# A change to a kernel

A Trainium2 kernel in raw Bass. Each change is traced through the code before it is run; then its result is given, and at the end why.

## The inputs

From the reference program:

~~~python
kernel_name = 'mk_seq_postln_d2_jaxref_r4_bc5e17'
~~~

The reference program's inputs, by name, type and shape:

~~~text
L0_attn_data: float32 [4, 512, 1024]
L0_attn_weight: float32 [1024, 1024]
L0_attn_mask: int32 [1024, 1024]
L0_ffn_gate_codes: int32 [2752, 1024]
L0_ffn_gate_scales: float32 [2752, 16]
L0_ffn_up_codes: int32 [2752, 1024]
L0_ffn_up_scales: float32 [2752, 16]
L0_ffn_down_codes: int32 [1024, 2752]
L0_ffn_down_scales: float32 [1024, 43]
L1_attn_wq: float32 [1024, 1024]
L1_attn_wk: float32 [1024, 1024]
L1_attn_wv: float32 [1024, 1024]
L1_attn_wo: float32 [1024, 1024]
L1_ffn_W: float32 [1024, 1024]
L1_ffn_b: float32 [1024]
L1_ffn_Wq: float32 [256, 1024]
L1_ffn_Wk: float32 [256, 1024]
L1_ffn_A: float32 [8, 16, 1024]
L1_ffn_Bm: float32 [8, 1024, 16]
~~~

## The kernel

This version passes the check below. Parts that the changes do not touch are left out, as marked.

~~~python
import numpy as np
import concourse.bass as bass
from concourse import mybir
from contextlib import ExitStack
F32 = mybir.dt.float32
F32R = mybir.dt.float32r
I32 = mybir.dt.int32
BF16 = mybir.dt.bfloat16
ALU = mybir.AluOpType
ACT = mybir.ActivationFunctionType
AX = mybir.AxisListType
P = 128
T, D = 2048, 1024
BATCH, SEQ = 4, 512
TILES = T // P
KT = D // P
BANK = 512
BLK = 32
I_FFN = 2752
CH = -(-I_FFN // P)
NF4_BLOCK = 64
HEADS, HD = 32, 32
GROUPS = 8
QK_GROUPS = 4
EXPERTS, DK, RANK = 8, 32, 16
EPS = 1e-5
SLOTS = 2
MASKED = -1e30
HI, LO = 0, 1
PASSES = ((LO, HI), (HI, LO), (HI, HI))
def one(ap):
    return ap.rearrange("a p n -> p (a n)")
class LayerNorm:
    STEPS = 15
    def __init__(self, nc, ctx, tag, sum_ready, seen, base=SLOTS, slots=2, in_place=False):
        sb = lambda name, shape, dt=F32: ctx.enter_context(nc.sbuf_tensor(f"{tag}_{name}", shape, dt))
        sem = lambda name: ctx.enter_context(nc.semaphore(f"{tag}_{name}"))
        self.nc = nc
        self.x = None if in_place else sb("x", [P, slots, D])
        self.stats = sb("stats", [P, slots, 2, 6])
        self.mv = sb("mv", [P, slots, 2])
        self.small = sb("small", [P, slots, 8])
        self.sum_ready, self.base = sum_ready, base
        self.steps = sem("steps")
        self.seen = seen
        self.x_ready = sem("x_ready")
# ... lines 47 to 71 left out
    def scalar(self, act, n, s, r, x_free=None, free_at=0):
        a, sm = self.nc.scalar, self.small[:, s, :]
        act.wait_ge(self.steps, (n + 1) * self.STEPS)
        if x_free is not None:
            act.wait_ge(x_free, free_at)
        a.activation(r if self.x is None else self.x[:, s, :], r, ACT.Identity, bias=sm[:, 4:5], scale=sm[:, 2:3]).then_inc(self.x_ready, 1)
class WeightSplit:
    def __init__(self, nc, ctx, tag, weight, w):
        sem = lambda name: ctx.enter_context(nc.semaphore(f"{tag}_{name}"))
        self.nc, self.weight, self.w = nc, weight, w
        self.raw = ctx.enter_context(nc.sbuf_tensor(f"{tag}_raw", [P, weight.shape[2]], F32))
        self.loaded, self.hi_ready, self.lo_ready = sem("loaded"), sem("hi_ready"), sem("lo_ready")
    def part(self, comp, k):
        return self.w[:, comp, bass.ds(k, 1), :].rearrange("p a n -> p (a n)")
    def sync(self, sp, k, first=False):
        if not first:
            sp.wait_ge(self.lo_ready, k)
        sp.dma_start(self.raw[:], one(self.weight[bass.ds(k, 1)])).then_inc(self.loaded, 16)
    def scalar(self, act, k):
        act.wait_ge(self.loaded, k * 16 + 16)
        self.nc.scalar.copy(self.part(HI, k), self.raw[:]).then_inc(self.hi_ready, 1)
    def vector(self, dve, k):
        dve.wait_ge(self.hi_ready, k + 1)
        self.nc.vector.tensor_tensor(self.part(LO, k), self.raw[:], self.part(HI, k).bitcast(F32),
                                     ALU.subtract).then_inc(self.lo_ready, 1)
def linear_ln(nc, tag, acts, resid, out, seen, weight=None, mask=None, w=None, side=None):
    with ExitStack() as ctx:
        sb = lambda name, shape, dt=F32: ctx.enter_context(nc.sbuf_tensor(f"{tag}_{name}", shape, dt))
        sem = lambda name: ctx.enter_context(nc.semaphore(f"{tag}_{name}"))
# ... lines 101 to 103 left out
        ps = ctx.enter_context(nc.psum_tensor(f"{tag}_ps", [P, 2, D], F32))
# ... lines 105 to 128 left out
        with nc.Block() as block:
# ... lines 130 to 177 left out
            def _(act):
                def split_hi(n, s, loads):
                    act.wait_ge(a_loaded[s], loads * 16)
                    act.wait_ge(y_ready, n + 1)
                    nc.scalar.copy(a[:, s, HI, :], a_raw[:, s, :]).then_inc(a_hi, 1)
                split_hi(0, 0, 1)
                split_hi(1, 1, 1)
                if mask is not None:
                    for k in range(KT):
                        act.wait_ge(w_masked, k + 1)
                        nc.scalar.copy(w[:, HI, k, :], w_raw[:, k % RAW, :]).then_inc(w_hi, 1)
                with act.Fori(0, TILES // 2 - 1) as j:
                    if side is not None:
                        side.scalar(act, j)
                    for s in range(2):
                        split_hi(j * 2 + 2 + s, s, j + 2)
                        ln.scalar(act, j * 2 + s, s, r[:, s, :], stored[s], j * 16 + 16)
                if side is not None:
                    side.scalar(act, KT - 1)
                for s in range(2):
                    ln.scalar(act, TILES - 2 + s, s, r[:, s, :], stored[s], TILES // 2 * 16)
            @block.vector
            def _(dve):
                v = nc.vector
                dve.sem_inc(sum_ready, SLOTS)
# ... lines 203 to 218 left out
                def weight_lo(k):
                    dve.wait_ge(w_hi, k + 1)
                    v.tensor_tensor(w[:, LO, k, :], w_raw[:, k % RAW, :], w[:, HI, k, :].bitcast(F32),
                                    ALU.subtract).then_inc(w_lo, 1)
                def split_lo(n, s):
                    dve.wait_ge(a_hi, n + 1)
                    v.tensor_tensor(a[:, s, LO, :], a_raw[:, s, :], a[:, s, HI, :].bitcast(F32),
                                    ALU.subtract).then_inc(a_lo, 1)
                def finish(n, s, loads):
                    dve.wait_ge(r_loaded[s], loads * 16)
                    dve.wait_ge(y_ready, n + SLOTS + 1)
                    v.tensor_tensor(r[:, s, :], ps[:, s, :], r[:, s, :], ALU.add).then_inc(sum_ready, 1)
# ... lines 231 to 254 left out
            def _(pe):
                pe.sem_inc(y_ready, SLOTS)
# ... lines 257 to 259 left out
                def products(s, h, kt):
                    for wa, wb in PASSES:
                        mm = nc.tensor.matmul(ps[:, s, h * BANK:(h + 1) * BANK], a[:, s, wa, kt * P:(kt + 1) * P],
# ... lines 263 to 266 left out
                def tile(n, s):
                    pe.wait_ge(a_lo, n + 1)
                    pe.wait_ge(sum_ready, n + 1)
                    for h in range(2):
                        for kt in range(KT):
                            mm = products(s, h, kt)
                    mm.then_inc(y_ready, 1)
                if mask is not None:
# ... lines 275 to 278 left out
                    for kt in range(KT):
# ... lines 280 to 282 left out
                        for s in range(2):
                            for h in range(2):
                                mm = products(s, h, kt)
                            if kt == KT - 1:
                                mm.then_inc(y_ready, 1)
# ... lines 288 to 290 left out
                with pe.Fori(1, TILES // 2) as j:
# ... lines 292 to 298 left out
def nf4_lines():
# ... lines 300 to 315 left out
    below.append(line(6, -1, [-NF4[6], np.float32(-1e-3)]))
    x = np.arange(16) - NF4_ZERO
    value = lambda lines: np.max([[np.float32(np.float64(np.float32(a)) * v + np.float64(np.float32(b))) for v in x]
# ... lines 319 to 370 stand in the diff
        above, below = sb("above", [P, D]), sb("below", [P, D])
        w = sb("w", [P, 2, 2, 2, D], F32R)
        act_g = sb("act_g", [P, 2, BANK])
        prod = sb("prod", [P, 2, BANK])
        ps = ctx.enter_context(nc.psum_tensor("up_ps", [P, 2, BATCH, BANK], F32))
# ... lines 376 to 379 left out
        folded = sem("folded")
        w_hi, w_lo = sem("w_hi"), sem("w_lo")
        down_stored = sem("down_stored")
# ... lines 383 to 388 stand in the diff
        LINES = hi_lines + lo_lines
        shifts = sb("shifts", [P, len(LINES)])
        shifts_set = sem("shifts_set")
        places = [above[:], line[:, 0, :], line[:, 1, :], line[:, 2, :],
                  below[:], line[:, 0, :], line[:, 1, :], line[:, 2, :]]
        def load_code(sp, c, m, slot):
            sp.dma_start(code[:, slot, :], one(codes[m][bass.ds(c, 1)])).then_inc(code_loaded[slot], 16)
        def load_scale(sp, c, m, slot):
            for h in range(2):
                dst = scale[64 * h:64 * h + 64, slot, :]
                if m == DOWN:
                    src = scales[m][bass.ds(c, 1), h, :].to_broadcast([64, D])
                    sp.dma_start(dst, src).then_inc(scale_loaded[slot], 16)
                else:
                    src = scales[m][bass.ds(c, 1), h].to_broadcast([64, KT, P])
                    sp.dma_start(dst.rearrange("p (k i) -> p k i", k=KT), src).then_inc(scale_loaded[slot], 16)
        def uses(k, slot):
            return (k - slot) // 2 + 1 if isinstance(k, int) else None
        with nc.Block() as block:
            @block.sync
            def _(sp):
                def after_unit(c, m, slot, k, c2, m2, load=True):
                    if load:
                        sp.wait_ge(line_ready, k * 8 + 8)
                        load_code(sp, c2, m2, slot)
                    if m == DOWN:
                        sp.wait_ge(folded, k * 8 + 8)
                        sp.dma_start(one(down_w[bass.ds(c, 1)]), scale[:, slot, :]).then_inc(down_stored, 16)
# ... lines 417 to 419 left out
                    if load:
                        load_scale(sp, c2, m2, slot)
                def store(c, tb):
                    sp.wait_ge(prod_ready, c * BATCH + tb + 1 + PS_FREE)
                    sp.dma_start(inter[bass.ds(c, 1), tb].rearrange("a p n -> p (a n)"),
                                 prod[:, tb % 2, :]).then_inc(prod_stored[tb % 2], 16)
                def nxt(c, m):
                    return (c + (m + 2) // 3, (m + 2) % 3)
# ... lines 428 to 433 stand in the diff
                    for tb in range(BATCH):
                        if tb < 3 and units:
                            k = (c + 1) * 3 + tb
                            after_unit(c + 1, tb, (odd + 1 + tb) % 2, k, *nxt(c + 1, tb), load=tb < loads)
                        store(c, tb)
                with sp.Fori(0, CH // 2 - 1) as j:
# ... lines 440 to 446 left out
            def _(act):
                def unit(k, slot):
                    act.wait_ge(centered, k + 1)
                    for i, (a, b) in enumerate(LINES):
# ... lines 451 to 454 left out
                        x = code[:, slot, :].bitcast(F32)
                        func = ACT.Relu if i in (0, 4) else ACT.Identity
                        nc.scalar.activation(places[i], x, func, bias=shifts[:, i:i + 1], scale=a).then_inc(line_ready, 1)
                def silu(c, tb):
                    act.wait_ge(gate_ready, c * BATCH + tb + 1)
                    act.wait_ge(prod_ready, c * BATCH + tb - 1 + PS_FREE)
                    nc.scalar.activation(act_g[:, tb % 2, :], ps[:, GATE, tb, :], ACT.Silu).then_inc(silu_ready, 1)
                def chunk(c, odd, units):
                    for tb in range(BATCH):
                        if tb < 3 and units:
                            unit((c + 1) * 3 + tb, (odd + 1 + tb) % 2)
                        silu(c, tb)
# ... lines 467 to 472 stand in the diff
                chunk(CH - 2, 0, True)
                chunk(CH - 1, 1, False)
            @block.vector
            def _(dve):
# ... lines 477 to 479 left out
                dve.sem_inc(prod_ready, PS_FREE)
                for s in range(2):
                    dve.sem_inc(prod_stored[s], 16)
                def center(k, slot, loads):
                    dve.wait_ge(code_loaded[slot], loads * 16)
                    v.tensor_scalar(code[:, slot, :].bitcast(F32), code[:, slot, :], float(NF4_ZERO), None,
                                    ALU.subtract).then_inc(centered, 1)
                def fold(k, slot, loads):
# ... lines 488 to 495 left out
                    v.tensor_tensor(above[:], above[:], below[:], ALU.subtract).then_inc(folded, 1)
                    dve.wait_ge(folded, k * 8 + 7)
                    dve.wait_ge(scale_loaded[slot], loads * 32)
                    v.tensor_tensor(scale[:, slot, :], above[:], scale[:, slot, :], ALU.mult).then_inc(folded, 1)
                def split(c, m, slot, odd, k):
                    dve.wait_ge(folded, k * 8 + 8)
                    dve.wait_ge(up_ready, c * BATCH + W_FREE - BATCH)
                    v.tensor_copy(w[:, odd, m, HI, :], scale[:, slot, :]).then_inc(w_hi, 1)
                    dve.wait_ge(w_hi, c * 2 + m + 1)
                    v.tensor_tensor(w[:, odd, m, LO, :], scale[:, slot, :], w[:, odd, m, HI, :].bitcast(F32),
                                    ALU.subtract).then_inc(w_lo, 1)
                def unit(c, m, odd, slot, k, loads, next_loads, more=True):
                    fold(k, slot, loads)
                    if more:
                        center(k + 1, 1 - slot, next_loads)
                    if m != DOWN:
                        split(c, m, slot, odd, k)
                def product(c, tb, stores):
                    s = tb % 2
                    dve.wait_ge(silu_ready, c * BATCH + tb + 1)
                    dve.wait_ge(up_ready, c * BATCH + tb + 1 + W_FREE)
                    dve.wait_ge(prod_stored[s], stores * 16)
                    v.tensor_tensor(prod[:, s, :], act_g[:, s, :], ps[:, UP, tb, :], ALU.mult).then_inc(prod_ready, 1)
# ... lines 519 to 524 stand in the diff
                            rest = 3 * odd + 3 + tb
                            unit(c + 1, tb, 1 - odd, rest % 2, half * 6 + rest, half * 3 + rest // 2 + 1,
                                 half * 3 + (rest + 1) // 2 + 1,
                                 more=not (isinstance(c, int) and c == CH - 2 and tb == 2))
                        product(c, tb, half * 4 + 2 * odd + tb // 2 + 1)
                with dve.Fori(0, CH // 2 - 1) as j:
# ... lines 531 to 535 left out
            def _(pe):
                pe.sem_inc(up_ready, W_FREE)
                def chunk(c, odd):
                    pe.wait_ge(w_lo, c * 2 + 2)
                    for tb in range(BATCH):
                        pe.wait_ge(prod_ready, c * BATCH + tb + 1)
                        for m, ready in ((GATE, gate_ready), (UP, up_ready)):
                            for kt in range(KT):
                                for wa, wb in PASSES:
                                    mm = nc.tensor.matmul(ps[:, m, tb, :], w[:, odd, m, wa, kt * P:(kt + 1) * P],
                                                          xT[:, wb, kt, tb * BANK:(tb + 1) * BANK],
# ... lines 547 to 552 stand in the diff
def ffn_down(nc, inter, weight, resid, out, seen):
    with ExitStack() as ctx:
        sb = lambda name, shape, dt=F32: ctx.enter_context(nc.sbuf_tensor(f"down_{name}", shape, dt))
        sem = lambda name: ctx.enter_context(nc.semaphore(f"down_{name}"))
# ... lines 557 to 561 left out
        ps = ctx.enter_context(nc.psum_tensor("down_ps", [P, 4, D], F32))
# ... lines 563 to 574 left out
        def over_k(eng, step, first):
            for k in range(HEAD):
                step(k, k % 2, k // 2, first)
            with eng.Fori(HEAD // 2, CH // 2) as j:
                for s in range(2):
                    step(j * 2 + s, s, j, first)
        with nc.Block() as block:
            @block.sync
            def _(sp):
                def block_of(tb, first):
                    def step(k, s, pair, first):
                        if first:
                            if not (isinstance(k, int) and k < 2):
                                sp.wait_ge(w_lo, k - 1)
                            sp.dma_start(w_raw[:, s, :], one(weight[bass.ds(k, 1)])).then_inc(w_loaded[s], 16)
                        if not (first and isinstance(k, int) and k < 2):
                            sp.wait_ge(a_lo, tb * CH + k - 1)
                        sp.dma_start(a_raw[:, s, :], inter[bass.ds(k, 1), bass.ds(tb, 1)].rearrange("a b p n -> p (a b n)")
# ... lines 593 to 595 left out
                        if isinstance(k, int) and RESID_AT <= k < RESID_AT + 4:
# ... lines 597 to 599 left out
                            sp.dma_start(r[:, t, :], one(resid[bass.ds(tb * 4 + t, 1)])).then_inc(r_loaded[t], 16)
                    over_k(sp, step, first)
                def store(tb, t):
                    sp.wait_ge(ln.x_ready, tb * 4 + t + 1)
                    sp.dma_start(one(out[bass.ds(tb * 4 + t, 1)]), r[:, t, :]).then_inc(stored[t], 16)
# ... lines 605 to 612 left out
            def _(act):
                def block_of(tb, first):
                    def step(k, s, pair, first):
                        if first:
                            act.wait_ge(w_loaded[s], pair * 16 + 16)
                            nc.scalar.copy(w[:, HI, bass.ds(k, 1), :].rearrange("p a n -> p (a n)"), w_raw[:, s, :]).then_inc(w_hi, 1)
                        act.wait_ge(a_loaded[s], (tb * (CH // 2) + pair) * 16 + 16)
                        act.wait_ge(used, tb * CH + k + 1)
                        nc.scalar.copy(a[:, s, HI, :], a_raw[:, s, :]).then_inc(a_hi, 1)
                        if isinstance(k, int) and not first and NORM_AT <= k < NORM_AT + 4:
                            ln.scalar(act, tb * 4 - 4 + k - NORM_AT, k - NORM_AT, r[:, k - NORM_AT, :])
                    over_k(act, step, first)
                block_of(0, True)
                with act.Fori(1, BATCH) as tb:
                    block_of(tb, False)
                for t in range(4):
                    ln.scalar(act, (BATCH - 1) * 4 + t, t, r[:, t, :])
            @block.vector
            def _(dve):
                def add(n, t, loads):
                    dve.wait_ge(r_loaded[t], loads * 16)
                    dve.wait_ge(y_ready, n + 1)
                    nc.vector.tensor_tensor(r[:, t, :], ps[:, t, :], r[:, t, :], ALU.add).then_inc(sum_ready, 1)
                def block_of(tb, first):
                    def step(k, s, pair, first):
                        if first:
# ... lines 639 to 641 left out
                            nc.vector.tensor_tensor(lo, w_raw[:, s, :], hi, ALU.subtract).then_inc(w_lo, 1)
                        dve.wait_ge(a_hi, tb * CH + k + 1)
                        nc.vector.tensor_tensor(a[:, s, LO, :], a_raw[:, s, :], a[:, s, HI, :].bitcast(F32),
                                                ALU.subtract).then_inc(a_lo, 1)
# ... lines 646 to 652 left out
                dve.sem_inc(sum_ready, 4)
                block_of(0, True)
                with dve.Fori(1, BATCH) as tb:
# ... lines 656 to 661 left out
            def _(pe):
                pe.sem_inc(used, SLOTS)
                def products(tb, k, s, start, last, first):
# ... lines 665 to 667 left out
                    for t in range(4):
                        if start:
                            pe.wait_ge(sum_ready, tb * 4 + t + 1)
                        for h in range(2):
                            for wa, wb in PASSES:
                                rhs = w[:, wb, bass.ds(k, 1), h * BANK:(h + 1) * BANK].rearrange("p a n -> p (a n)")
                                mm = nc.tensor.matmul(ps[:, t, h * BANK:(h + 1) * BANK], a[:, s, wa, t * P:(t + 1) * P], rhs,
                                                      start=(start and (wa, wb) == PASSES[0]),
                                                      stop=(last and (wa, wb) == PASSES[-1]))
                        if last and t < 3:
                            mm.then_inc(y_ready, 1)
                    if last:
                        mm.then_inc(y_ready, 1)
                        pe.wait_ge(y_ready, tb * 4 + 4)
                        pe.sem_inc(used, 1)
                    else:
                        mm.then_inc(used, 1)
                def block_of(tb, first):
                    products(tb, 0, 0, True, False, first)
                    products(tb, 1, 1, False, False, first)
                    with pe.Fori(1, CH // 2 - 1) as j:
                        products(tb, j * 2, 0, False, False, first)
                        products(tb, j * 2 + 1, 1, False, False, first)
                    products(tb, CH - 2, 0, False, False, first)
                    products(tb, CH - 1, 1, False, True, first)
# ... lines 693 to 699 stand in the diff
        sem = lambda name: ctx.enter_context(nc.semaphore(f"qk_{name}"))
        w_raw = sb("w_raw", [P, KT * 2 * P])
        w = sb("w", [P, 2, 2, KT, 2, P], F32R)
        table = sb("table", [P, 2, 2, SEQ])
# ... lines 704 to 709 stand in the diff
        turned = sem("turned")
        out_hi, out_lo = sem("out_hi"), sem("out_lo")
        stored = [sem(f"stored{s}") for s in range(2)]
        W_FREE = 2 * BATCH
        PS_FREE = 2 * 6
        T_FREE = 2
        with nc.Block() as block:
# ... lines 717 to 722 stand in the diff
                        sp.wait_ge(w_lo, u + 1)
                        sp.dma_start(w_raw[:], one(weight[bass.ds(u + 1, 1)])).then_inc(w_loaded, 16)
                    for b in range(BATCH):
                        n, s = u * BATCH + b, b % 2
                        sp.wait_ge(out_lo, n * 2 + 2 + T_FREE)
                        for comp in range(2):
                            for ab in range(2):
                                sp.dma_start(out[bass.ds(u, 1), b, :, comp, ab].rearrange("a h j n -> (a h) j n"),
                                             o[:, s, comp, ab, :].bitcast(F32)).then_inc(stored[s], 16)
                with sp.Fori(0, UNITS - 1) as u:
                    unit(u)
                unit(UNITS - 1, last=True)
                for s in range(2):
                    sp.wait_ge(stored[s], (UNITS * BATCH // 2 + 1) * 64)
            @block.scalar
            def _(act):
                def split_hi(u, s):
                    act.wait_ge(w_loaded, u * 16 + 16)
                    act.wait_ge(y_ready, u * BATCH + BATCH)
                    nc.scalar.copy(w[:, s, HI].rearrange("p k a i -> p (k a i)"), w_raw[:]).then_inc(w_hi, 1)
                def outputs(u, b, stores):
                    n, s = u * BATCH + b, b % 2
                    for ab in range(2):
                        act.wait_ge(turned, n * 6 + 3 + 3 * ab + PS_FREE)
                        if ab == 0:
                            act.wait_ge(stored[s], stores * 64)
                        nc.scalar.copy(o[:, s, HI, ab, :], t[:, 2 * ab, :]).then_inc(out_hi, 1)
                def unit(u, s, more=True):
                    for b in range(BATCH):
                        outputs(u, b, u * 2 + b // 2 + 1)
# ... lines 753 to 758 stand in the diff
                unit(UNITS - 2, 0)
                unit(UNITS - 1, 1, more=False)
            @block.vector
            def _(dve):
                v = nc.vector
                def split_lo(u, s):
                    dve.wait_ge(w_hi, u + 1)
                    v.tensor_tensor(w[:, s, LO].rearrange("p k a i -> p (k a i)"), w_raw[:],
                                    w[:, s, HI].rearrange("p k a i -> p (k a i)").bitcast(F32),
                                    ALU.subtract).then_inc(w_lo, 1)
                def rotate(u, b, m):
                    n, s = u * BATCH + b, b % 2
                    dve.wait_ge(y_ready, n + 1 + W_FREE)
                    for ab in range(2):
                        dve.wait_ge(out_lo, n * 2 + ab - 1 + T_FREE)
                        v.tensor_tensor(t[:, 2 * ab, :], ps[:, s, 0, :], table[:, m, ab, :], ALU.mult).then_inc(turned, 1)
                        v.tensor_tensor(t[:, 2 * ab + 1, :], ps[:, s, 1, :], table[:, m, 1 - ab, :], ALU.mult).then_inc(turned, 1)
                        dve.wait_ge(turned, n * 6 + 3 * ab + 2 + PS_FREE)
                        v.tensor_tensor(t[:, 2 * ab, :], t[:, 2 * ab, :], t[:, 2 * ab + 1, :],
                                        ALU.add if ab else ALU.subtract).then_inc(turned, 1)
                    for ab in range(2):
                        dve.wait_ge(out_hi, n * 2 + ab + 1)
                        v.tensor_tensor(o[:, s, LO, ab, :], t[:, 2 * ab, :], o[:, s, HI, ab, :].bitcast(F32),
                                        ALU.subtract).then_inc(out_lo, 1)
                for s in range(2):
# ... lines 784 to 796 stand in the diff
                with dve.Fori(QK_GROUPS // 2, UNITS // 2 - 1) as j:
                    unit(j * 2, 0, 1)
                    unit(j * 2 + 1, 1, 1)
                unit(UNITS - 2, 0, 1)
                unit(UNITS - 1, 1, 1, more=False)
# ... lines 802 to 807 stand in the diff
                        pe.wait_ge(w_lo, u + 1)
                        for b in range(BATCH):
                            n, s = u * BATCH + b, b % 2
                            pe.wait_ge(turned, n * 6 + 6)
                            for ab in range(2):
                                for kt in range(KT):
                                    for wa, wb in PASSES:
                                        mm = nc.tensor.matmul(ps[:, s, ab, :], w[:, slot, wa, kt, ab, :],
                                                              xT[:, wb, kt, b * BANK:(b + 1) * BANK],
                                                              start=(kt == 0 and (wa, wb) == PASSES[0]),
                                                              stop=(kt == KT - 1 and (wa, wb) == PASSES[-1]))
                            mm.then_inc(y_ready, 1)
def project_v(nc, xT, weight, out):
    with ExitStack() as ctx:
        sb = lambda name, shape, dt=F32: ctx.enter_context(nc.sbuf_tensor(f"v_{name}", shape, dt))
        sem = lambda name: ctx.enter_context(nc.semaphore(f"v_{name}"))
# ... lines 824 to 826 left out
        ps = ctx.enter_context(nc.psum_tensor("v_ps", [P, TILES // 2, BANK], F32))
# ... lines 828 to 833 left out
        with nc.Block() as block:
            @block.sync
            def _(sp):
                for half in range(2):
                    for kt in range(0, KT, 2):
                        if half:
                            sp.wait_ge(w_lo, kt + 2)
                        sp.dma_start(w_raw[:, kt:kt + 2, :].rearrange("p k n -> p (k n)"),
                                     weight[half][:, kt * BANK:(kt + 2) * BANK]).then_inc(w_loaded[kt // 2], 16)
                with sp.Fori(0, 2) as half:
                    for n in range(TILES):
                        sp.wait_ge(taken, half * TILES + n + 1 + PS_FREE)
                        sp.dma_start(out[bass.ds(half * 2, 2), n // 4, n % 4].rearrange("u p c -> p u c"),
                                     o[:, n % 2, :].rearrange("p (u c) -> p u c", u=2)).then_inc(stored[n % 2], 16)
                for s in range(2):
                    sp.wait_ge(stored[s], (TILES + 1) * 16)
            @block.scalar
            def _(act):
                def split_hi(half, kt):
                    act.wait_ge(w_loaded[kt // 2], half * 16 + 16)
                    nc.scalar.copy(w[:, half, HI, kt, :], w_raw[:, kt, :]).then_inc(w_hi, 1)
                for half in range(2):
                    for kt in range(KT):
                        split_hi(half, kt)
                with act.Fori(0, 2) as half:
                    for n in range(TILES):
                        act.wait_ge(y_ready, half * TILES + n + 1)
                        act.wait_ge(stored[n % 2], (half * (TILES // 2) + n // 2 + 1) * 16)
                        nc.scalar.copy(o[:, n % 2, :], ps[:, n % (TILES // 2), :]).then_inc(taken, 1)
            @block.vector
            def _(dve):
                dve.sem_inc(taken, PS_FREE)
                for s in range(2):
                    dve.sem_inc(stored[s], 16)
                for half in range(2):
                    for kt in range(KT):
                        dve.wait_ge(w_hi, half * KT + kt + 1)
                        nc.vector.tensor_tensor(w[:, half, LO, kt, :], w_raw[:, kt, :], w[:, half, HI, kt, :].bitcast(F32),
                                                ALU.subtract).then_inc(w_lo, 1)
            @block.tensor
            def _(pe):
                with pe.Fori(0, 2) as half:
                    for group in range(2):
                        for kt in range(KT):
                            pe.wait_ge(w_lo, half * KT + kt + 1)
                            for t in range(TILES // 2):
                                n = group * (TILES // 2) + t
                                if kt == 0:
                                    pe.wait_ge(taken, half * TILES + n + 1)
                                for wa, wb in PASSES:
                                    rhs = w[:, bass.ds(half, 1), wb, kt, :].rearrange("p a n -> p (a n)")
                                    mm = nc.tensor.matmul(ps[:, t, :], xT[:, wa, kt, n * P:(n + 1) * P], rhs,
                                                          start=(kt == 0 and (wa, wb) == PASSES[0]),
                                                          stop=(kt == KT - 1 and (wa, wb) == PASSES[-1]))
                                if kt == KT - 1:
                                    mm.then_inc(y_ready, 1)
def attention(nc, ident, ident_b, above_b, qk, v, out, side, seen):
# ... lines 891 to 900 left out
    with ExitStack() as ctx:
        sb = lambda name, shape, dt=F32: ctx.enter_context(nc.sbuf_tensor(f"at_{name}", shape, dt))
        sem = lambda name: ctx.enter_context(nc.semaphore(f"at_{name}"))
        qk_sb = sb("qk", [P, 2, 2, 2, SEQ], F32R)
# ... lines 905 to 922 left out
        turned = sem("turned")
# ... lines 924 to 933 left out
        with nc.Block() as block:
            @block.sync
            def _(sp):
                def load_pair(n, p, s):
                    sp.wait_ge(s_ready, (n * 8 + 2 * p - 2) * 3 + S_BASE)
                    for m in range(2):
                        src = qk[m, bass.ds(n, 1), 2 * p:2 * p + 2].rearrange("a h c r t -> (a c) r h t")
                        for rows in range(4):
                            comp = rows % 2 if m == 0 else rows // 2
# ... lines 943 to 979 left out
            def _(pool):
                g = nc.gpsimd
                g.memset(vp[:], 0.0).then_inc(zeros_set, 1)
                pool.wait_ge(zeros_set, 1)
                def spread_v(n, gg):
                    if gg == 0:
                        pool.wait_ge(v_loaded, n * 16 + 16)
                    pool.wait_ge(head_done, n * 8 + gg * 4 - 4 + DONE_BASE)
                    pool.sem_inc(seen, 1)
                    g.tensor_copy(spread(gg), vc[:, :, gg * P:(gg + 1) * P].rearrange(
                        "p k (j d) -> p k j d", j=4)).then_inc(vp_ready, 1)
                with pool.Fori(0, NS) as n:
                    for gg in range(2):
                        spread_v(n, gg)
# ... lines 994 to 1079 left out
            def _(pe):
                def scores(n, hh):
                    i, slot = n * 8 + hh, (hh // 2) % 2
# ... lines 1083 to 1138 left out
        def _(pool):
            nc.gpsimd.memset(ident[:], 0.0).then_inc(filled, 1)
            nc.gpsimd.memset(above[:], 0.0).then_inc(filled, 1)
            pool.wait_ge(filled, 2)
            nc.gpsimd.affine_select(out=ident[:], in_=ident[:], compare_op=ALU.not_equal, fill=1.0, base=0,
                                    pattern=[[-1, P]], channel_multiplier=1).then_inc(shaped, 1)
            nc.gpsimd.affine_select(out=above[:], in_=above[:], compare_op=ALU.is_ge, fill=MASKED, base=0,
                                    pattern=[[-1, P]], channel_multiplier=1).then_inc(shaped, 1)
        @block.vector
        def _(dve):
            dve.wait_ge(shaped, 2)
            nc.vector.tensor_copy(ident_b[:], ident[:]).then_inc(ready, 1)
            nc.vector.tensor_copy(above_b[:], above[:]).then_inc(ready, 1)
        @block.tensor
        def _(pe):
            pe.wait_ge(ready, 2)
def ffn_lora(nc, x, w, bias, lora_b, ident, out, seen):
# ... lines 1156 to 1158 left out
    with ExitStack() as ctx:
        sb = lambda name, shape, dt=F32: ctx.enter_context(nc.sbuf_tensor(f"lora_{name}", shape, dt))
        sem = lambda name: ctx.enter_context(nc.semaphore(f"lora_{name}"))
# ... lines 1162 to 1164 left out
        xn = sb("xn", [P, 2, D])
        xT = sb("xT", [P, 2, 2, KT * P], F32R)
# ... lines 1167 to 1180 left out
        x_loaded = [sem(f"x_loaded{s}") for s in range(2)]
# ... lines 1182 to 1192 left out
        with nc.Block() as block:
# ... lines 1194 to 1216 left out
            def _(pool):
                for s in range(2):
                    pool.sem_inc(stored[s], 16)
                pool.wait_ge(bias_loaded, 16)
                with pool.Fori(0, TILES // 2) as j:
                    for s in range(2):
                        pool.wait_ge(x_loaded[s], j * 16 + 16)
                        pool.wait_ge(stored[s], j * 16 + 16)
                        pool.sem_inc(seen, 1)
                        nc.gpsimd.tensor_tensor(r[:, s, :], xn[:, s, :], bias_sb[:], ALU.add).then_inc(r_ready, 1)
            @block.scalar
            def _(act):
                a = nc.scalar
                act.sem_inc(ln.x_ready, X_BASE)
                def split_x(n, s):
                    act.wait_ge(x_turned, n + 1)
                    a.copy(xT[:, s, HI, :], ps_x[:]).then_inc(x_hi, 1)
                def tile(n, s, more=True):
# ... lines 1235 to 1240 left out
                    a.copy(hT[:, HI, :], ps_h).then_inc(h_hi, 1)
# ... lines 1242 to 1244 left out
                a.copy(b[:, HI, :], b_raw[:]).then_inc(b_hi, 1)
# ... lines 1246 to 1251 left out
            def _(dve):
                v = nc.vector
                dve.sem_inc(sum_ready, SLOTS)
                def split_x(n, s):
                    dve.wait_ge(x_hi, n + 1)
                    v.tensor_tensor(xT[:, s, LO, :], ps_x[:], xT[:, s, HI, :].bitcast(F32), ALU.subtract).then_inc(x_lo, 1)
                def tile(n, s, more=True):
# ... lines 1259 to 1279 left out
                    v.tensor_tensor(hT[:, LO, :], ps_h, hT[:, HI, :].bitcast(F32), ALU.subtract).then_inc(h_lo, 1)
# ... lines 1281 to 1286 left out
                v.tensor_tensor(b[:, LO, :], b_raw[:], b[:, HI, :].bitcast(F32), ALU.subtract).then_inc(b_lo, 1)
# ... lines 1288 to 1293 left out
            def _(pe):
                def transposes(s, loads):
                    pe.wait_ge(x_loaded[s], loads * 16)
# ... lines 1297 to 1299 left out
                def product(into, s, at, width, stop=True):
                    for kt in range(KT):
                        for wa, wb in PASSES:
                            m = nc.tensor.matmul(into, xT[:, s, wa, kt * P:(kt + 1) * P], w[:, wb, kt, at:at + width],
# ... lines 1304 to 1306 left out
                def tile(n, s, loads, more=True):
# ... lines 1308 to 1315 left out
                    nc.tensor.transpose(ps_h, h[:], ident[:]).then_inc(h_turned, 1)
# ... lines 1317 to 1326 left out
                with pe.Fori(0, TILES // 2 - 1) as j:
# ... lines 1328 to 1331 left out
def build(nc, x, x_turned, attn_w, attn_mask, codes, scales, qk_w, v_w, tables, o_w, lora_w, bias, lora_b, out):
    dram = lambda name, *shape: nc.dram_tensor(f"between_{name}", shape, F32, kind="Internal").ap()
    x1, x2, x3 = (dram(f"x{i}", TILES, P, D) for i in (1, 2, 3))
    down_w = dram("down_w", CH, P, D)
    inter = dram("inter", CH, BATCH, P, SEQ)
    qk = dram("qk", 2 * QK_GROUPS, BATCH, 8, 2, 2, HD // 2, SEQ)
    v = dram("v", QK_GROUPS, BATCH, SEQ // P, P, 2 * P)
    heads = dram("heads", QK_GROUPS, TILES, P, 2 * P)
    with ExitStack() as ctx:
        sb = lambda name, dt: ctx.enter_context(nc.sbuf_tensor(name, [P, P], dt))
        ident, above = sb("ident", F32), sb("above", F32)
        ident_b, above_b = sb("ident_b", BF16), sb("above_b", BF16)
# ... lines 1344 to 1356 stand in the diff
            with ExitStack() as beside:
                attention(nc, ident, ident_b, above_b,
                          qk.rearrange("(m u) b h c a j t -> m (u b) h c (a j) t", m=2),
# ... lines 1360 to 1362 left out
            lora_wt = late.enter_context(nc.sbuf_tensor("lora_wt", [P, 2, KT, lora_w.shape[2]], F32R))
            with ExitStack() as beside:
                linear_ln(nc, "l1", heads.rearrange("u n p i -> n p u i"), x2, x3, seen, w=o_wt,
                          side=WeightSplit(nc, beside, "lora_wt", lora_w, lora_wt))
            ffn_lora(nc, x3, lora_wt, bias, lora_b, ident, out, seen)
def kernel(L0_attn_data, L0_attn_weight, L0_attn_mask, L0_ffn_gate_codes, L0_ffn_gate_scales, L0_ffn_up_codes,
# ... lines 1369 to 1379 left out
    put("attn_w", np.asarray(L0_attn_weight).T.reshape(KT, P, D))
    put("attn_mask", np.asarray(L0_attn_mask).T.reshape(KT, P, D))
# ... lines 1382 to 1389 left out
    put("down_codes", np.pad(np.asarray(L0_ffn_down_codes).T, ((0, pad), (0, 0)),
# ... lines 1391 to 1393 left out
    put("down_scales", np.pad(np.asarray(L0_ffn_down_scales).T,
# ... lines 1395 to 1420 left out
~~~

## The check

Each version is built for the chip and then run in the instruction-level simulator with its race detector on. The run must end, and the outputs must be finite and agree with the reference within bounds. A version can fail by a data race, a semaphore race, a deadlock, NaN or inf, wrong values, a read of memory that it has not written, or a refusal by the build. The simulator fills memory that was never written with NaN and refuses most reads of bytes that still belong to an earlier tile.

## Change 1, to the kernel above

~~~diff
--- before.py
+++ after.py
@@ -319,52 +319,56 @@
                                   for a, b in lines] + [np.zeros(16)], axis=0)
     assert np.array_equal(np.float32(value(above)) - np.float32(value(below)), NF4)
     return above, below
-def transpose_tokens(nc, tag, x, xT, ident):
-    with ExitStack() as ctx:
-        sb = lambda name, shape, dt=F32: ctx.enter_context(nc.sbuf_tensor(f"{tag}_{name}", shape, dt))
+class TokenTranspose:
+    PAIRS = TILES // 2
+    def __init__(self, nc, ctx, tag, x, xT, ident, xn, ps):
         sem = lambda name: ctx.enter_context(nc.semaphore(f"{tag}_{name}"))
-        xn = sb("xn", [P, 2, D])
-        ps = ctx.enter_context(nc.psum_tensor(f"{tag}_ps", [P, 2, D], F32))
-        x_loaded = [sem(f"x_loaded{s}") for s in range(2)]
-        turned, hi_ready, lo_ready = sem("turned"), sem("hi_ready"), sem("lo_ready")
-        part = lambda comp, n: xT[:, comp, :, bass.ds(n * P, P)]
-        with nc.Block() as block:
-            @block.sync
-            def _(sp):
-                for s in range(2):
-                    sp.dma_start(xn[:, s, :], x[s]).then_inc(x_loaded[s], 16)
-                with sp.Fori(1, TILES // 2) as j:
-                    for s in range(2):
-                        sp.wait_ge(turned, j * 2 + s - 1)
-                        sp.dma_start(xn[:, s, :], one(x[bass.ds(j * 2 + s, 1)])).then_inc(x_loaded[s], 16)
-            @block.tensor
-            def _(pe):
-                with pe.Fori(0, TILES // 2) as j:
-                    for s in range(2):
-                        pe.wait_ge(x_loaded[s], j * 16 + 16)
-                        pe.wait_ge(lo_ready, j * 2 + s + 1)
-                        for kt in range(KT):
-                            mm = nc.tensor.transpose(ps[:, s, kt * P:(kt + 1) * P], xn[:, s, kt * P:(kt + 1) * P], ident[:])
-                        mm.then_inc(turned, 1)
-            @block.scalar
-            def _(act):
-                with act.Fori(0, TILES // 2) as j:
-                    for s in range(2):
-                        act.wait_ge(turned, j * 2 + s + 1)
-                        nc.scalar.copy(part(HI, j * 2 + s), ps[:, s, :].rearrange("p (k t) -> p k t", k=KT)).then_inc(hi_ready, 1)
-            @block.vector
-            def _(dve):
-                dve.sem_inc(lo_ready, SLOTS)
-                with dve.Fori(0, TILES // 2) as j:
-                    for s in range(2):
-                        dve.wait_ge(hi_ready, j * 2 + s + 1)
-                        nc.vector.tensor_tensor(part(LO, j * 2 + s), ps[:, s, :].rearrange("p (k t) -> p k t", k=KT),
-                                                part(HI, j * 2 + s).bitcast(F32), ALU.subtract).then_inc(lo_ready, 1)
+        self.nc, self.x, self.xT, self.ident, self.xn, self.ps = nc, x, xT, ident, xn, ps
+        self.loaded = [sem(f"x_loaded{s}") for s in range(2)]
+        self.turned, self.hi_ready, self.lo_ready = sem("turned"), sem("hi_ready"), sem("lo_ready")
+    def psum(self, s):
+        return self.ps[s].rearrange("p m (k t) -> p m k t", t=P)
+    def part(self, comp, n):
+        return self.xT[:, comp, :, bass.ds(n * P, P)].rearrange("p (m k) t -> p m k t", m=2)
+    def sync(self, sp):
+        def load(j, slot):
+            for s in range(2):
+                sp.dma_start(self.xn[2 * slot + s], one(self.x[bass.ds(j * 2 + s, 1)])).then_inc(self.loaded[slot], 16)
+        load(0, 0)
+        load(1, 1)
+        with sp.Fori(1, self.PAIRS // 2) as i:
+            for slot in range(2):
+                sp.wait_ge(self.turned, i * 4 + 2 * slot - 2)
+                load(i * 2 + slot, slot)
+    def tensor(self, pe, start, end):
+        with pe.Fori(start // 2, end // 2) as i:
+            for slot in range(2):
+                pe.wait_ge(self.loaded[slot], i * 32 + 32)
+                for s in range(2):
+                    pe.wait_ge(self.lo_ready, i * 4 + 2 * slot + s + 1)
+                    for kt in range(KT):
+                        mm = self.nc.tensor.transpose(self.ps[s][:, kt // 4, kt % 4 * P:(kt % 4 + 1) * P],
+                                                      self.xn[2 * slot + s][:, kt * P:(kt + 1) * P], self.ident[:])
+                    mm.then_inc(self.turned, 1)
+    def scalar(self, act, start, end):
+        with act.Fori(start, end) as j:
+            for s in range(2):
+                act.wait_ge(self.turned, j * 2 + s + 1)
+                self.nc.scalar.copy(self.part(HI, j * 2 + s), self.psum(s)).then_inc(self.hi_ready, 1)
+    def vector(self, dve, start, end):
+        if start == 0:
+            dve.sem_inc(self.lo_ready, SLOTS)
+        with dve.Fori(start, end) as j:
+            for s in range(2):
+                dve.wait_ge(self.hi_ready, j * 2 + s + 1)
+                self.nc.vector.tensor_tensor(self.part(LO, j * 2 + s), self.psum(s),
+                                             self.part(HI, j * 2 + s).bitcast(F32), ALU.subtract).then_inc(self.lo_ready, 1)
 GATE, UP, DOWN = range(3)
-def ffn_up(nc, xT, codes, scales, down_w, inter):
+def ffn_up(nc, x, ident, codes, scales, down_w, inter):
     with ExitStack() as ctx:
         sb = lambda name, shape, dt=F32: ctx.enter_context(nc.sbuf_tensor(f"up_{name}", shape, dt))
         sem = lambda name: ctx.enter_context(nc.semaphore(f"up_{name}"))
+        xT = sb("xT", [P, 2, KT, T], F32R)
         code = sb("code", [P, 2, D], I32)
         scale = sb("scale", [P, 2, D])
         line = sb("line", [P, 3, D])
@@ -383,6 +387,9 @@
         gate_ready, up_ready = sem("gate_ready"), sem("up_ready")
         silu_ready, prod_ready = sem("silu_ready"), sem("prod_ready")
         prod_stored = [sem(f"prod_stored{s}") for s in range(2)]
+        turn = TokenTranspose(nc, ctx, "t1", x, xT, ident,
+                              [w[:, 1, m, comp, :].bitcast(F32) for m in range(2) for comp in range(2)],
+                              [ps[:, m, 2:4, :] for m in range(2)])
         W_FREE = 2 * BATCH
         PS_FREE = BATCH
         hi_lines, lo_lines = nf4_lines()
@@ -428,6 +435,7 @@
                 for m in (GATE, UP):
                     load_code(sp, 0, m, m % 2)
                     load_scale(sp, 0, m, m % 2)
+                turn.sync(sp)
                 for m in range(3):
                     after_unit(0, m, m % 2, m, *nxt(0, m))
                 def chunk(c, odd, units, loads=3):
@@ -467,6 +475,8 @@
                 act.wait_ge(shifts_set, len(LINES))
                 for k in range(3):
                     unit(k, k % 2)
+                    if k < 2:
+                        turn.scalar(act, k * 4, k * 4 + 4)
                 with act.Fori(0, CH // 2 - 1) as j:
                     chunk(j * 2, 0, True)
                     chunk(j * 2 + 1, 1, True)
@@ -519,6 +529,8 @@
                 center(0, 0, 1)
                 for k in range(3):
                     unit(0, k, 0, k % 2, k, k // 2 + 1, (k + 1) // 2 + 1)
+                    if k < 2:
+                        turn.vector(dve, k * 4, k * 4 + 4)
                 def chunk(c, odd, units, half):
                     for tb in range(BATCH):
                         if tb < 3 and units:
@@ -547,6 +559,8 @@
                                                           start=(kt == 0 and (wa, wb) == PASSES[0]),
                                                           stop=(kt == KT - 1 and (wa, wb) == PASSES[-1]))
                             mm.then_inc(ready, 1)
+                turn.tensor(pe, 0, turn.PAIRS)
+                pe.wait_ge(turn.lo_ready, TILES + SLOTS)
                 with pe.Fori(0, CH // 2) as j:
                     chunk(j * 2, 0)
                     chunk(j * 2 + 1, 1)
@@ -693,7 +707,7 @@
                 block_of(0, True)
                 with pe.Fori(1, BATCH) as tb:
                     block_of(tb, False)
-def project_qk(nc, xT, weight, tables, out):
+def project_qk(nc, x, ident, xT, weight, tables, out):
     UNITS = 2 * QK_GROUPS
     with ExitStack() as ctx:
         sb = lambda name, shape, dt=F32: ctx.enter_context(nc.sbuf_tensor(f"qk_{name}", shape, dt))
@@ -704,6 +718,10 @@
         t = sb("t", [P, 4, SEQ])
         o = sb("o", [P, 2, 2, 2, SEQ], F32R)
         ps = ctx.enter_context(nc.psum_tensor("qk_ps", [P, 2, 2, BANK], F32))
+        turn = TokenTranspose(nc, ctx, "t2", x, xT, ident,
+                              [w[:, 1, comp].bitcast(F32).rearrange("p k a i -> p (k a i)")[:, h * D:(h + 1) * D]
+                               for comp in range(2) for h in range(2)],
+                              [ps[:, s] for s in range(2)])
         table_loaded = sem("table_loaded")
         w_loaded, w_hi, w_lo = sem("w_loaded"), sem("w_hi"), sem("w_lo")
         y_ready = sem("y_ready")
@@ -717,6 +735,7 @@
             @block.sync
             def _(sp):
                 sp.dma_start(w_raw[:], weight[0]).then_inc(w_loaded, 16)
+                turn.sync(sp)
                 sp.dma_start(table[:], tables.rearrange("m i p n -> p m i n")).then_inc(table_loaded, 16)
                 def unit(u, last=False):
                     if not last:
@@ -753,6 +772,7 @@
                         if b == 0 and more:
                             split_hi(u + 1, 1 - s)
                 split_hi(0, 0)
+                turn.scalar(act, 0, turn.PAIRS)
                 with act.Fori(0, UNITS // 2 - 1) as j:
                     unit(j * 2, 0)
                     unit(j * 2 + 1, 1)
@@ -784,13 +804,14 @@
                     dve.sem_inc(stored[s], 64)
                 dve.sem_inc(turned, PS_FREE)
                 dve.sem_inc(out_lo, T_FREE)
-                dve.wait_ge(table_loaded, 16)
                 def unit(u, s, m, more=True):
                     for b in range(BATCH):
                         rotate(u, b, m)
                         if b == 0 and more:
                             split_lo(u + 1, 1 - s)
                 split_lo(0, 0)
+                turn.vector(dve, 0, turn.PAIRS)
+                dve.wait_ge(table_loaded, 16)
                 with dve.Fori(0, QK_GROUPS // 2) as j:
                     unit(j * 2, 0, 0)
                     unit(j * 2 + 1, 1, 0)
@@ -802,6 +823,8 @@
             @block.tensor
             def _(pe):
                 pe.sem_inc(y_ready, W_FREE)
+                turn.tensor(pe, 0, turn.PAIRS)
+                pe.wait_ge(turn.lo_ready, TILES + SLOTS)
                 with pe.Fori(0, UNITS // 2) as j:
                     for slot in range(2):
                         u = j * 2 + slot
@@ -1344,13 +1367,10 @@
         seen = ctx.enter_context(nc.semaphore("seen"))
         make_constants(nc, ident, above, ident_b, above_b)
         linear_ln(nc, "l0", x_turned, x, x1, seen, weight=attn_w, mask=attn_mask)
-        with nc.sbuf_tensor("xT1", [P, 2, KT, T], F32R) as xT:
-            transpose_tokens(nc, "t1", x1, xT, ident)
-            ffn_up(nc, xT, codes, scales, down_w, inter)
+        ffn_up(nc, x1, ident, codes, scales, down_w, inter)
         ffn_down(nc, inter, down_w, x1, x2, seen)
-        with nc.sbuf_tensor("xT2", [P, 2, KT, T], F32R) as xT:
-            transpose_tokens(nc, "t2", x2, xT, ident)
-            project_qk(nc, xT, qk_w, tables, qk)
+        with nc.sbuf_tensor("xT", [P, 2, KT, T], F32R) as xT:
+            project_qk(nc, x2, ident, xT, qk_w, tables, qk)
             project_v(nc, xT, v_w, v)
         with ExitStack() as late:
             o_wt = late.enter_context(nc.sbuf_tensor("o_wt", [P, 2, KT, D], F32R))
~~~

### Trace

1. Hunks in order.
- `transpose_tokens` becomes class `TokenTranspose`: borrowed buffers `xn[0..3]` and `ps[0..1]`, semaphores `x_loaded0/1`, `turned`, `hi_ready`, `lo_ready`.
- `ffn_up` now takes `x, ident` and allocates `xT` itself.
- `turn` "t1" takes `w[:, 1, m, comp, :]` as `xn` and `ps[:, m, 2:4, :]` as PSUM.
- SP: `turn.sync(sp)` goes between the first loads and the first `after_unit` calls.
- ACT: `turn.scalar(act, k * 4, k * 4 + 4)` after units 0 and 1.
- DVE: `turn.vector(dve, k * 4, k * 4 + 4)` after units 0 and 1.
- PE: `turn.tensor(pe, 0, turn.PAIRS)` and a wait on `lo_ready` for 18, before the chunks.
- `project_qk`: "t2" borrows `w[:, 1, comp]` halves and all of `ps`; SP, ACT, DVE and PE calls are added, and the `table_loaded` wait moves later.
- `build`: calls rewired, one `xT` shared by `project_qk` and `project_v`.

2. Class shapes. `xn[i]` is [128, 1024] fp32. For t1, `ps[s]` is [128, 2, 512], two banks, so `kt // 4` picks the bank and `kt % 4 * P` the column: eight 128-wide transposes fill both banks. `psum(s)` gives [128, 2, 4, 128] and `part` splits `KT` = 8 as (2, 4), so the shapes match and kt order agrees. The operands are SBUF in and PSUM out for TensorE, which is legal. VectorE has one PSUM input and one SBUF input. Nothing is refused here by the printed rules.

3. Class semaphores alone. PE waits `loaded[slot] >= i * 32 + 32`. Each `load` gives two DMAs of 16, so i=0 needs 32 and i=3 needs 128. Can a partial count from two loads pass? The reload of slot 0 at i=1 waits `turned >= 2`, which PE raises only after 32 arrived. The full count is therefore always required, matching the Trainium skill's DMA page, where only the full increment means all data landed. This closes.

4. PSUM reuse in t1. Tile n waits `lo_ready >= n + 1`; with the preset 2, that means the lows of tiles 0..n-2 are done. Tile 2 needs 3, so tile 0 is done. The same banks are next written by `chunk` matmuls, behind `pe.wait_ge(turn.lo_ready, TILES + SLOTS)` = 18, which is all 16 tiles.

5. Borrowed `w[:, 1]`. The first DVE write there is `split(1, ...)`, whose own wait is `up_ready >= 1 * 4 + 8 - 4` = 8, already met by the preset. Is it ordered after the transposes that read `xn`? DVE runs both `turn.vector` calls first. Its last wait is `hi_ready >= 16`, which ACT raises after `turned >= 16`, on completion of the last transpose. That closes the reuse, provided these loops finish.

6. Do the t1 loops finish among four queues that now interleave other work? SP printed order: `load_code`/`load_scale` for GATE (slot 0) and UP (slot 1), then `turn.sync`, then `after_unit(0, 0, ...)`. After the first loads, `code_loaded[0]` = 16 and `code_loaded[1]` = 16. In `turn.sync`, `load(0, 0)` and `load(1, 1)` go at once. Then the waits on `turned`, `i * 4 + 2 * slot - 2`: i=1 gives 2 and 4; i=2 gives 6 and 8; i=3 gives 10 and 12. SP cannot pass `turn.sync` before `turned` reaches 12.

7. DVE order. `center(0, 0, 1)` needs `code_loaded[0] >= 16`, met. For k=0, `unit(0, 0, 0, 0, 0, 1, 1)` folds unit 0, then `center(1, 1, 1)` needs `code_loaded[1] >= 16`, met; `split` needs `up_ready >= 4`, met by 8. `turn.vector(dve, 0, 4)` presets `lo_ready` to 2 and does pairs 0..3, tiles 0..7, ending at `lo_ready` = 10. For these tiles SP needs at most `turned` 4 to send pair 3, so this part runs.

8. DVE at k=1. `unit(0, 1, 0, 1, 1, 1, 2)`: `fold(1, 1, 1)` uses lines from ACT's unit 1 and `scale_loaded[1] >= 32`, both available. Then `more` is True by default, so `center(2, 0, 2)` waits `code_loaded[0] >= 32`. Who supplies the second 16? Unit 2 is DOWN of chunk 0. `nxt(0, 0)` = (0 + 2 // 3, 2) = (0, 2), so `after_unit(0, 0, 0, 0, 0, 2)` calls `load_code(sp, 0, DOWN, 0)`. That is on SP after `turn.sync`. The only `load_code` calls printed ahead of it are the two initial ones.

9. Can SP get there first? It needs `turned >= 12`, so tiles 10 and 11 must be transposed. PE tile 10 is i=2, slot=1, s=0: `lo_ready >= 4 * 2 + 2 + 0 + 1` = 11. With `lo_ready` at 10, PE completes tiles 0..9 (tile 9 needs 10) and stops with `turned` = 10. SP passes the waits for 6, 8 and 10 and stops at 12. The eleventh `lo_ready` count comes from tile 8, in `turn.vector(dve, 4, 8)`, which DVE reaches only after unit 1, and hence after `center(2, 0, 2)`.

10. Might ACT break the ring? ACT runs unit 0, tiles 0..7, unit 1 (`centered >= 2`, met), then copies tiles 8 and 9 and waits for `turned >= 11`. It raises only `line_ready`, `hi_ready` and the like, none of which is waited on in the ring. Could an unseen preset lift `code_loaded[0]`? `center(0, 0, 1)` uses `loads * 16` with no offset, and a preset would let it run before its load, so the passing count excludes one. The ring is SP on `turned` 12, PE on `lo_ready` 11, DVE on `code_loaded[0]` 32, SP.

11. Remaining places. `project_qk`: SP sends `weight[0]` before `turn.sync`; DVE's `split_lo(0, 0)` needs only that load, and the `table_loaded` wait comes after `turn.vector`, while the table DMA follows `turn.sync`. No ring forms there. `w[:, 1]` there is written by `split_hi(1, 1)` after ACT's whole `turn.scalar`, ordered after the transposes by `turned >= 16`. PE's 18 count guards `ps`. The removed blocks' barriers are covered for `xT` by that same count.

12. Weighing. The printed waits fix the stop on every schedule: no timing lets SP pass 12 or DVE pass 32. It is met in `ffn_up`, before `project_qk`, and no race or unwritten read was found ahead of it. The forecast is a hang in `ffn_up`, with `turned` at 10, `lo_ready` at 10 and `code_loaded[0]` at 16.

Verdict before the run: it deadlocks (chance of passing: 3 in 100).

### Result

The version deadlocked.

~~~text
DeadlockException: Deadlock detected!
simulate(): machine quiescent with 22 timeline(s) still parked — deadlock:
  Core 0: SP waits for PE, PE waits for DVE, DVE waits for SP.
  The program has branches, so an instruction said to be still to come may never run.
  Core 0: SP is stuck at I-10228 (FusedRegOps, just before kernel.py:336): t1_turned (S
~~~

## Trying a fix

Trace steps 8 to 10 found this fault: the message's SP, PE, DVE ring has SP parked on `t1_turned`, which step 9 puts at 10 against 12. The message is cut after that name. A repair must send unit 2's code between the reloads for `i` = 1 and 2.

~~~diff
--- before.py
+++ after.py
@@ -331,14 +331,19 @@
     def part(self, comp, n):
         return self.xT[:, comp, :, bass.ds(n * P, P)].rearrange("p (m k) t -> p m k t", m=2)
-    def sync(self, sp):
+    def sync(self, sp, between=None):
         def load(j, slot):
             for s in range(2):
                 sp.dma_start(self.xn[2 * slot + s], one(self.x[bass.ds(j * 2 + s, 1)])).then_inc(self.loaded[slot], 16)
-        load(0, 0)
-        load(1, 1)
-        with sp.Fori(1, self.PAIRS // 2) as i:
+        def reload(i):
             for slot in range(2):
                 sp.wait_ge(self.turned, i * 4 + 2 * slot - 2)
                 load(i * 2 + slot, slot)
+        load(0, 0)
+        load(1, 1)
+        reload(1)
+        if between is not None:
+            between()
+        with sp.Fori(2, self.PAIRS // 2) as i:
+            reload(i)
     def tensor(self, pe, start, end):
         with pe.Fori(start // 2, end // 2) as i:
@@ -436,6 +441,6 @@
                     load_code(sp, 0, m, m % 2)
                     load_scale(sp, 0, m, m % 2)
-                turn.sync(sp)
-                for m in range(3):
+                turn.sync(sp, lambda: after_unit(0, GATE, 0, 0, *nxt(0, GATE)))
+                for m in range(1, 3):
                     after_unit(0, m, m % 2, m, *nxt(0, m))
                 def chunk(c, odd, units, loads=3):
~~~

Pairs 0 to 3 go out first, so tiles 0 to 7 finish and ACT and DVE reach unit 1. The GATE call then needs only unit 0's results, and it lifts `code_loaded[0]` to 32 before SP waits for `turned` 10 and 12. DVE passes `center(2, 0, 2)` and reaches tile 8. Units 1 and 2 keep their order. The risk is a left-out wait in `after_unit`, likely on `w_lo`, or a race that the hang hid; neither seems probable. Chance of passing: 88 in 100.

The patched version passed the check.

The pass confirms that the early GATE call breaks the ring; the patched version was not run on a chip. The patch cures the fault, and the loads of pairs 4 to 7 now queue behind that call's waits. "A repair must send unit 2's code between the reloads for `i` = 1 and 2" is too strong: by the printed waits, any place before SP's wait for 12 would do. That the call needs "only unit 0's results" rests on left-out lines 417 to 419.

## Why change 1 failed

The rule is from the code: each queue takes its waits in order, so a load that another queue needs cannot stand behind a wait that this other queue makes reachable only after it has waited for that load. Before the change `transpose_tokens` had its own `nc.Block()` and held no unit work, so none of its waits depended on a code load, and the `turned` counts could all be reached before the first one. A chip would hang too (not run), since the Trainium skill's page "Debugging Trainium Hangs" counts unsatisfiable semaphore waits among the causes of hangs.

The trace in hindsight. The cause reached is the real one. Steps 8 and 9 decided it and hold: the second `code_loaded[0]` increment behind `turn.sync`, and `lo_ready` 11 for tile 10.

Step 7 took `fold` and the unit 0 line work as able to run, with part of `fold` left out; step 10 reasoned from the passing count that no preset lifts `code_loaded[0]`. The message's ring, with DVE waiting for SP, fits both, though the part printed names no semaphore for DVE. Step 11's view of `project_qk` is supported by the patched version, where `turn.sync(sp)` still runs whole there, with nothing sent in between.

To carry over. When a phase with its own waits is merged into queues that interleave other work, check for each queue whether a load that another queue needs midway is issued behind a wait that only a later part of that other queue can satisfy, directly or through a third queue.
